# Period schedule of the value projections across the attention quads

A Trainium2 kernel in raw Bass, reviewed for correctness before it was run.

## The reference

~~~python
import numpy as np
import jax
import jax.numpy as jnp
def _softmax(x, axis=-1):
    return jax.nn.softmax(x, axis=axis)
def _gelu(x):
    return jax.nn.gelu(x, approximate=True)
def _silu(x):
    return jax.nn.silu(x)
def _sigmoid(x):
    return jax.nn.sigmoid(x)
def _layernorm(x, axis=-1, eps=1e-05):
    m = jnp.mean(x, axis=axis, keepdims=True)
    v = jnp.var(x, axis=axis, keepdims=True)
    return (x - m) / jnp.sqrt(v + eps)
def _scatter_add(tgt, idx, src, axis=0):
    return tgt.at[idx].add(src)
def _segment_sum(src, seg, n):
    return jax.ops.segment_sum(src, seg, n)
kernel_name = 'mk_pixart_seq_d1_seqx_r4_915f68'
def setup_inputs(seed: int=0):
    np.random.seed(seed)
    _w = jnp.asarray
    def _rec_inputs():
        import jax
        import jax.numpy as jnp
        _rk = jax.random.key(seed)
        x = -0.0005207 + 1.001 * jax.random.normal(jax.random.fold_in(_rk, 1), (4, 512, 256), jnp.float32)
        _lenS = 512 - jax.random.randint(jax.random.fold_in(_rk, 7), (4,), 0, max(1, 512 // 4) + 1, jnp.int32)
        _lenS2 = 512 - jax.random.randint(jax.random.fold_in(_rk, 8), (4,), 0, max(1, 512 // 4) + 1, jnp.int32)
        cond_1024 = 0.000887014 + 1.03683 * jax.random.normal(jax.random.fold_in(_rk, 11), (4, 256), jnp.float32)
        _ctx_768P = jax.random.normal(jax.random.fold_in(_rk, 12), (4, 16, 192), jnp.float32)
        _ctx_768c = jax.random.dirichlet(jax.random.fold_in(_rk, 512), 0.3 * jnp.ones((16,), jnp.float32), (4, 512))
        _ctx_768t = jnp.einsum('bsk,bkd->bsd', _ctx_768c, _ctx_768P)
        _ctx_768t = _ctx_768t * jax.lax.rsqrt(jnp.mean(jnp.square(_ctx_768t)) + 1e-12) * 0.953939
        ctx_768 = 0.000599585 + 1.00006 * (_ctx_768t + 0.3 * jax.random.normal(jax.random.fold_in(_rk, 612), (4, 512, 192), jnp.float32))
        return (x, cond_1024, ctx_768)
    x, cond_1024, ctx_768 = _rec_inputs()
    def _L0_xcond_setup():
        import jax, jax.numpy as jnp
        import numpy as np
        B, N, M = (2, 256, 128)
        D, H, DH = (256, 16, 64)
        MID = H * DH
        DC = 192
        MULT = 4
        EPS = 1e-05
        def _ln(x, w, b):
            mu = jnp.mean(x, -1, keepdims=True)
            var = jnp.mean((x - mu) ** 2, -1, keepdims=True)
            return (x - mu) * jax.lax.rsqrt(var + EPS) * w + b
        def _sincos(n, d):
            inv = 1.0 / 10000.0 ** (jnp.arange(0, d, 2, dtype=jnp.float32) / d)
            ang = jnp.arange(n, dtype=jnp.float32)[:, None] * inv[None, :]
            return (jnp.sin(ang), jnp.cos(ang))
        def _rope(x, sin, cos):
            s = sin[None, None]
            c = cos[None, None]
            xe = x[..., ::2]
            xo = x[..., 1::2]
            re = xe * c - xo * s
            ro = xe * s + xo * c
            return jnp.stack((re, ro), axis=-1).reshape(x.shape)
        def _heads(t):
            b, n, _ = t.shape
            return t.reshape(b, n, H, DH).transpose(0, 2, 1, 3)
        def _attn(xq, ctx, wq, wkv, wo, bo):
            q = _heads(xq @ wq)
            k, v = jnp.split(ctx @ wkv, 2, axis=-1)
            k = _heads(k)
            v = _heads(v)
            sq, cq = _sincos(q.shape[2], DH)
            sk, ck = _sincos(k.shape[2], DH)
            q = _rope(q, sq, cq)
            k = _rope(k, sk, ck)
            sim = jnp.einsum('bhnd,bhmd->bhnm', q, k) * DH ** (-0.5)
            a = jax.nn.softmax(sim, axis=-1)
            o = jnp.einsum('bhnm,bhmd->bhnd', a, v)
            o = o.transpose(0, 2, 1, 3).reshape(xq.shape[0], xq.shape[1], MID)
            return o @ wo + bo
        def _adaln(x, c, lw, lb, gw, gb, bw, bb):
            g = (c @ gw + gb)[:, None, :]
            bt = (c @ bw + bb)[:, None, :]
            return _ln(x, lw, lb) * (1.0 + g) + bt
        ks = jax.random.split(jax.random.key(seed), 24)
        s = 0.02
        inp = {'x': jax.random.normal(ks[0], (B, N, D), jnp.float32), 'cond': jax.random.normal(ks[1], (B, D), jnp.float32), 'context': jax.random.normal(ks[2], (B, M, DC), jnp.float32), 'ln1_w': jnp.ones((D,), jnp.float32), 'ln1_b': jnp.zeros((D,), jnp.float32), 'g1_w': jax.random.normal(ks[3], (D, D), jnp.float32) * s, 'g1_b': jnp.zeros((D,), jnp.float32), 'b1_w': jax.random.normal(ks[4], (D, D), jnp.float32) * s, 'b1_b': jnp.zeros((D,), jnp.float32), 'ln2_w': jnp.ones((D,), jnp.float32), 'ln2_b': jnp.zeros((D,), jnp.float32), 'g2_w': jax.random.normal(ks[5], (D, D), jnp.float32) * s, 'g2_b': jnp.zeros((D,), jnp.float32), 'b2_w': jax.random.normal(ks[6], (D, D), jnp.float32) * s, 'b2_b': jnp.zeros((D,), jnp.float32), 'sa_wq': jax.random.normal(ks[7], (D, MID), jnp.float32) * s, 'sa_wkv': jax.random.normal(ks[8], (D, 2 * MID), jnp.float32) * s, 'sa_wo': jax.random.normal(ks[9], (MID, D), jnp.float32) * s, 'sa_bo': jnp.zeros((D,), jnp.float32), 'ca_lnc_w': jnp.ones((DC,), jnp.float32), 'ca_lnc_b': jnp.zeros((DC,), jnp.float32), 'ca_wq': jax.random.normal(ks[10], (D, MID), jnp.float32) * s, 'ca_wkv': jax.random.normal(ks[11], (DC, 2 * MID), jnp.float32) * s, 'ca_wo': jax.random.normal(ks[12], (MID, D), jnp.float32) * s, 'ca_bo': jnp.zeros((D,), jnp.float32), 'ff_w1': jax.random.normal(ks[13], (D, MULT * D), jnp.float32) * s, 'ff_b1': jnp.zeros((MULT * D,), jnp.float32), 'ff_w2': jax.random.normal(ks[14], (MULT * D, D), jnp.float32) * s, 'ff_b2': jnp.zeros((D,), jnp.float32)}
        return inp
    _L0_xcond_all = _L0_xcond_setup()
    _L0_xcond_in = {k: v for k, v in _L0_xcond_all.items() if k in ('ln1_w', 'ln1_b', 'g1_w', 'g1_b', 'b1_w', 'b1_b', 'ln2_w', 'ln2_b', 'g2_w', 'g2_b', 'b2_w', 'b2_b', 'sa_wq', 'sa_wkv', 'sa_wo', 'sa_bo', 'ca_lnc_w', 'ca_lnc_b', 'ca_wq', 'ca_wkv', 'ca_wo', 'ca_bo', 'ff_w1', 'ff_b1', 'ff_w2', 'ff_b2')}
    del _L0_xcond_all
    return {'x': x, 'cond_1024': cond_1024, 'ctx_768': ctx_768, 'L0_xcond_ln1_w': _L0_xcond_in['ln1_w'], 'L0_xcond_ln1_b': _L0_xcond_in['ln1_b'], 'L0_xcond_g1_w': _L0_xcond_in['g1_w'], 'L0_xcond_g1_b': _L0_xcond_in['g1_b'], 'L0_xcond_b1_w': _L0_xcond_in['b1_w'], 'L0_xcond_b1_b': _L0_xcond_in['b1_b'], 'L0_xcond_ln2_w': _L0_xcond_in['ln2_w'], 'L0_xcond_ln2_b': _L0_xcond_in['ln2_b'], 'L0_xcond_g2_w': _L0_xcond_in['g2_w'], 'L0_xcond_g2_b': _L0_xcond_in['g2_b'], 'L0_xcond_b2_w': _L0_xcond_in['b2_w'], 'L0_xcond_b2_b': _L0_xcond_in['b2_b'], 'L0_xcond_sa_wq': _L0_xcond_in['sa_wq'], 'L0_xcond_sa_wkv': _L0_xcond_in['sa_wkv'], 'L0_xcond_sa_wo': _L0_xcond_in['sa_wo'], 'L0_xcond_sa_bo': _L0_xcond_in['sa_bo'], 'L0_xcond_ca_lnc_w': _L0_xcond_in['ca_lnc_w'], 'L0_xcond_ca_lnc_b': _L0_xcond_in['ca_lnc_b'], 'L0_xcond_ca_wq': _L0_xcond_in['ca_wq'], 'L0_xcond_ca_wkv': _L0_xcond_in['ca_wkv'], 'L0_xcond_ca_wo': _L0_xcond_in['ca_wo'], 'L0_xcond_ca_bo': _L0_xcond_in['ca_bo'], 'L0_xcond_ff_w1': _L0_xcond_in['ff_w1'], 'L0_xcond_ff_b1': _L0_xcond_in['ff_b1'], 'L0_xcond_ff_w2': _L0_xcond_in['ff_w2'], 'L0_xcond_ff_b2': _L0_xcond_in['ff_b2']}
def reference(x, cond_1024, ctx_768, L0_xcond_ln1_w, L0_xcond_ln1_b, L0_xcond_g1_w, L0_xcond_g1_b, L0_xcond_b1_w, L0_xcond_b1_b, L0_xcond_ln2_w, L0_xcond_ln2_b, L0_xcond_g2_w, L0_xcond_g2_b, L0_xcond_b2_w, L0_xcond_b2_b, L0_xcond_sa_wq, L0_xcond_sa_wkv, L0_xcond_sa_wo, L0_xcond_sa_bo, L0_xcond_ca_lnc_w, L0_xcond_ca_lnc_b, L0_xcond_ca_wq, L0_xcond_ca_wkv, L0_xcond_ca_wo, L0_xcond_ca_bo, L0_xcond_ff_w1, L0_xcond_ff_b1, L0_xcond_ff_w2, L0_xcond_ff_b2):
    import jax
    import jax.numpy as jnp
    def _L0_xcond_ref(x, cond, context, ln1_w, ln1_b, g1_w, g1_b, b1_w, b1_b, ln2_w, ln2_b, g2_w, g2_b, b2_w, b2_b, sa_wq, sa_wkv, sa_wo, sa_bo, ca_lnc_w, ca_lnc_b, ca_wq, ca_wkv, ca_wo, ca_bo, ff_w1, ff_b1, ff_w2, ff_b2):
        import jax, jax.numpy as jnp
        import numpy as np
        B, N, M = (2, 256, 128)
        D, H, DH = (256, 16, 64)
        MID = H * DH
        DC = 192
        MULT = 4
        EPS = 1e-05
        def _ln(x, w, b):
            mu = jnp.mean(x, -1, keepdims=True)
            var = jnp.mean((x - mu) ** 2, -1, keepdims=True)
            return (x - mu) * jax.lax.rsqrt(var + EPS) * w + b
        def _sincos(n, d):
            inv = 1.0 / 10000.0 ** (jnp.arange(0, d, 2, dtype=jnp.float32) / d)
            ang = jnp.arange(n, dtype=jnp.float32)[:, None] * inv[None, :]
            return (jnp.sin(ang), jnp.cos(ang))
        def _rope(x, sin, cos):
            s = sin[None, None]
            c = cos[None, None]
            xe = x[..., ::2]
            xo = x[..., 1::2]
            re = xe * c - xo * s
            ro = xe * s + xo * c
            return jnp.stack((re, ro), axis=-1).reshape(x.shape)
        def _heads(t):
            b, n, _ = t.shape
            return t.reshape(b, n, H, DH).transpose(0, 2, 1, 3)
        def _attn(xq, ctx, wq, wkv, wo, bo):
            q = _heads(xq @ wq)
            k, v = jnp.split(ctx @ wkv, 2, axis=-1)
            k = _heads(k)
            v = _heads(v)
            sq, cq = _sincos(q.shape[2], DH)
            sk, ck = _sincos(k.shape[2], DH)
            q = _rope(q, sq, cq)
            k = _rope(k, sk, ck)
            sim = jnp.einsum('bhnd,bhmd->bhnm', q, k) * DH ** (-0.5)
            a = jax.nn.softmax(sim, axis=-1)
            o = jnp.einsum('bhnm,bhmd->bhnd', a, v)
            o = o.transpose(0, 2, 1, 3).reshape(xq.shape[0], xq.shape[1], MID)
            return o @ wo + bo
        def _adaln(x, c, lw, lb, gw, gb, bw, bb):
            g = (c @ gw + gb)[:, None, :]
            bt = (c @ bw + bb)[:, None, :]
            return _ln(x, lw, lb) * (1.0 + g) + bt
        attn_in = _adaln(x, cond, ln1_w, ln1_b, g1_w, g1_b, b1_w, b1_b)
        x = _attn(attn_in, attn_in, sa_wq, sa_wkv, sa_wo, sa_bo) + x
        cross_in = _adaln(x, cond, ln1_w, ln1_b, g1_w, g1_b, b1_w, b1_b)
        ctx_n = _ln(context, ca_lnc_w, ca_lnc_b)
        x = _attn(cross_in, ctx_n, ca_wq, ca_wkv, ca_wo, ca_bo) + x
        ffn_in = _adaln(x, cond, ln2_w, ln2_b, g2_w, g2_b, b2_w, b2_b)
        h = jax.nn.gelu(ffn_in @ ff_w1 + ff_b1, approximate=False)
        x = h @ ff_w2 + ff_b2 + x
        return x
    x = _L0_xcond_ref(x, cond_1024, ctx_768, L0_xcond_ln1_w, L0_xcond_ln1_b, L0_xcond_g1_w, L0_xcond_g1_b, L0_xcond_b1_w, L0_xcond_b1_b, L0_xcond_ln2_w, L0_xcond_ln2_b, L0_xcond_g2_w, L0_xcond_g2_b, L0_xcond_b2_w, L0_xcond_b2_b, L0_xcond_sa_wq, L0_xcond_sa_wkv, L0_xcond_sa_wo, L0_xcond_sa_bo, L0_xcond_ca_lnc_w, L0_xcond_ca_lnc_b, L0_xcond_ca_wq, L0_xcond_ca_wkv, L0_xcond_ca_wo, L0_xcond_ca_bo, L0_xcond_ff_w1, L0_xcond_ff_b1, L0_xcond_ff_w2, L0_xcond_ff_b2)
    return x
_drawn_inputs = setup_inputs
def setup_inputs(seed=0):
    import zlib
    import numpy as np
    out = dict(_drawn_inputs(seed))
    spreads = {'L0_xcond_ln1_w': (1.0, 0.6),
     'L0_xcond_ln1_b': (0.0, 0.384),
     'L0_xcond_g1_b': (0.0, 0.8),
     'L0_xcond_b1_b': (0.0, 0.358),
     'L0_xcond_ln2_w': (1.0, 0.6),
     'L0_xcond_ln2_b': (0.0, 0.618),
     'L0_xcond_g2_b': (0.0, 0.693),
     'L0_xcond_b2_b': (0.0, 0.764),
     'L0_xcond_sa_bo': (0.0, 0.1),
     'L0_xcond_ca_lnc_w': (1.0, 0.6),
     'L0_xcond_ca_lnc_b': (0.0, 0.531),
     'L0_xcond_ca_bo': (0.0, 0.1),
     'L0_xcond_ff_b1': (0.0, 0.271),
     'L0_xcond_ff_b2': (0.0, 0.1)}
    factors = {'L0_xcond_g1_w': 7.83, 'L0_xcond_sa_wq': 8.0, 'L0_xcond_ca_wq': 8.0}
    for name, (base, spread) in spreads.items():
        noise = np.random.default_rng([zlib.crc32(name.encode()), seed]).standard_normal(out[name].shape)
        drawn = base * np.exp(spread * noise) if base else spread * noise
        out[name] = jnp.asarray(drawn.astype(out[name].dtype))
    for name, factor in factors.items():
        out[name] = (out[name] * factor).astype(out[name].dtype)
    return out
~~~

## The kernel before

This version deadlocked:

~~~text
DeadlockException: Deadlock detected!
simulate(): machine quiescent with 6 timeline(s) still parked — deadlock:
  core 0 I-111: parked on SemWait { wait: SyncWait { sync_type: semaphore, id: 129, ant_name: Some("rotated"), wait_mode: sem_ge_imm, wait_value: Some(9), wait_reg: None }, receive_overhead_ns: 0 }
  core 0 I-1221: parked on SemWait { wait: SyncWait { sync_type: semaphore, id: 128, ant_name: Some("roped"), wait_mode: sem_ge_imm, wait_value: Some(10), wait_reg: None }, receive_overhead_ns: 8 }
  core 0 I-12722: parked on SemWait { wait: SyncWait { sync_type: semaphore, id: 127, ant_name: Some("projected"), wait_mode: sem_ge_imm, wait_value: Some(9), wait_reg: None }, receive_overhead_ns: 11 }
  core 0 I-2404: parked on SemWait { wait: SyncWait { sync_type: semaphore, id: 141, ant_name: Some("averaged"), wait_mode: sem_ge_imm, wait_value: Some(4), wait_reg: None }, receive_overhead_ns: 8 }
  core 0 I-2407: parked on DeviceAcquire { device: Engine { engine: Activation, component: WAIT_STAGE }, role: OTHER, parts: DeviceParts { mask: 65535, mode: 0 } }
  core 0 I-5069: parked on SemWait { wait: SyncWait { sync_type: semaphore, id: 137, ant_name: Some("v_kept"), wait_mode: sem_ge_imm, wait_value: Some(2), wait_reg: None }, receive_overhead_ns: 12 }
  Core 0: PE waits for ACT, ACT waits for PE.
[cut]
~~~

Parts that the change does not touch are left out, as marked.

~~~python
import concourse.bass as bass
from concourse import mybir
from contextlib import ExitStack
F32 = mybir.dt.float32
F32R = mybir.dt.float32r
ALU = mybir.AluOpType
ACT = mybir.ActivationFunctionType
AX = mybir.AxisListType
NB = 4
N = 512
TT = N // 128
D = 256
KT = D // 128
DC = 192
CK = DC // KT
DH = 64
H = 16
NP = H // 2
FF = 4 * D
FT = FF // 128
EPS = 1e-5
QKV = 3 * 128
WQKV = KT * QKV
WPACK = WQKV + D
PAIRS = 2 * NP * NB
QUADS = PAIRS // 2
FIRST = -4
JOBS = 2 * QUADS
SCALE = DH ** -0.5
LOADS = (5, 7)
def build(nc, x_d, ctx_d, pack_d, cond_d, ada_d, cols_d, ctxln_d, rows_d, w1_d, w2_d, rope_d, out_d):
    stack = ExitStack()
    with stack:
        attention_only = ExitStack()
        def sb(name, shape, dt=F32, where=stack):
            return where.enter_context(nc.sbuf_tensor(name, shape, dt))
        def sem(name):
            return stack.enter_context(nc.semaphore(name))
        x = sb("x", [128, NB, TT, D])
        xn_hi = sb("xn_hi", [128, NB, KT, N], F32R)
        xn_lo = sb("xn_lo", [128, NB, KT, N], F32R)
        ident = sb("ident", [128, 128])
        zero = sb("zero", [128, 1])
        cols = sb("cols", [128, 8 * KT + FT])
        cond = sb("cond", [128, KT, NB])
        ada_scale = sb("ada_scale", [128, 2, KT, NB])
        ada_shift = sb("ada_shift", [128, 2, KT, NB])
        ada_g1 = sb("ada_g1", [128, 2, KT, NB])
        ada_gb = sb("ada_gb", [128, 2, KT, NB])
        bias_rows = sb("bias_rows", [128, 3, D])
        stats = sb("stats", [128, TT, 6])
        mean_var = sb("mean_var", [128, TT, 2])
        rstd = sb("rstd", [128, TT])
        var_eps = sb("var_eps", [128, TT])
        newton = sb("newton", [128, TT])
        centre = sb("centre", [128, TT])
        z = sb("z", [128, TT, D])
        def asb(name, shape, dt=F32):
            return sb(name, shape, dt, attention_only)
        ctx_hi = asb("ctx_hi", [128, NB, KT, N], F32R)
        ctx_lo = asb("ctx_lo", [128, NB, KT, N], F32R)
        w_raw = asb("w_raw", [128, 4, 2 * D])
        tmp = asb("tmp", [128, 2, 2, N])
        lo = asb("lo", [128, 4, 2, N], F32R)
        hi = asb("hi", [128, 2, 2, N], F32R)
        w_hi = asb("w_hi", [128, 4, 2 * D], F32R)
        w_lo = asb("w_lo", [128, 4, 2 * D], F32R)
        rope = asb("rope", [128, 2, N])
        eo = asb("eo", [128, 2, N])
        v = asb("v", [128, 2, TT, D])
        probs = asb("probs", [128, TT, 2, N])
        acc = asb("acc", [128, 2, 2, N])
        neg_max = asb("neg_max", [128, 2, 2, TT])
        max_rows = asb("max_rows", [128, N], F32R)
        pick = asb("pick", [128, 128], F32R)
        ones = asb("ones", [128, DH])
        av = asb("av", [128, N])
        inv = asb("inv", [128, N])
        o_hi = asb("o_hi", [128, 2, N], F32R)
        o_lo = asb("o_lo", [128, 2, N], F32R)
        ctx_in = asb("ctx_in", [128, TT, DC])
        ctx_ln = asb("ctx_ln", [CK, 2, KT])
        attention_only.close()
        w1_hi = sb("w1_hi", [128, KT, FF], F32R)
        w1_lo = sb("w1_lo", [128, KT, FF], F32R)
        w2_hi = sb("w2_hi", [128, FT, D], F32R)
        w2_lo = sb("w2_lo", [128, FT, D], F32R)
        w1_raw = sb("w1_raw", [128, KT, FF])
        w2_raw = sb("w2_raw", [128, FT, D])
        hid = sb("hid", [128, 4, N])
        hid_hi = sb("hid_hi", [128, 4, N], F32R)
        hid_lo = sb("hid_lo", [128, 4, N], F32R)
        ada_w = probs[:, 0:2, :, :].rearrange("p m k d -> p (m k d)")\
            .rearrange("p (m k d) -> p m k d", m=4, k=KT)
        rope_rows = acc[:, 0, 0, 0:2 * TT * 32].rearrange("p (s t f) -> p s t f", s=2, t=TT)
        y = z.rearrange("p t d -> p (t d)").rearrange("p (r n) -> p r n", r=2)
        raw_qk = lo.bitcast(F32)
        ps = stack.enter_context(nc.psum_tensor("ps", [128, 8, N], F32))
        def v_ps(u, r):
            return ps[:, (3 if u == QUADS - 1 else 5) + r, :]
        def sum_ps(g):
            return ps[:, 6 if g == PAIRS - 1 else 0, :]
        av_ps = ps[:, 1, :]
        job_ps = (ps[:, 3, :], ps[:, 4, :])
        side_ps = (ps[:, 5, :], ps[:, 6, :])
        last_ps = (ps[:, 7, :], ps[:, 6, :])
        def ln_ps(n, r):
            return ps[:, (6 if n >= LAST - 1 else 2, 7)[r], :]
        def score_ps(i):
            return ps[:, 2 * (i % 2):2 * (i % 2) + 2, :]
        def peak_ps(i):
            return ps[:, 4 + 2 * (i % 2):6 + 2 * (i % 2), :]
        ada_in = sem("ada_in")
        ada2_in = sem("ada2_in")
        cols_in = sem("cols_in")
        rope_in = sem("rope_in")
        rows_in = sem("rows_in")
        x_in = [sem(f"x_in{b}") for b in range(NB)]
        ctx_loaded = sem("ctx_loaded")
        const_ready = sem("const_ready")
        ada_mm = sem("ada_mm")
        ada_step = sem("ada_step")
        rope_wide = sem("rope_wide")
        rope_turned = sem("rope_turned")
        rope_kept = sem("rope_kept")
        ln_step = sem("ln_step")
        ln_guess = sem("ln_guess")
        ln_newton = sem("ln_newton")
        ln_rows = sem("ln_rows")
        ln_turned = sem("ln_turned")
        ln_scaled = sem("ln_scaled")
        ln_split = sem("ln_split")
        biased = sem("biased")
        w_loaded = sem("w_loaded")
        w_high = sem("w_high")
        w_split = sem("w_split")
        projected = sem("projected")
        roped = sem("roped")
        rotated = sem("rotated")
        landed = sem("landed")
        qk_high = sem("qk_high")
        qk_low = sem("qk_low")
        peaked = sem("peaked")
        maxed = sem("maxed")
        max_landed = sem("max_landed")
        v_projected = sem("v_projected")
        v_kept = sem("v_kept")
        scored = sem("scored")
        exped = sem("exped")
        added = sem("added")
        averaged = sem("averaged")
        av_kept = sem("av_kept")
        summed = sem("summed")
        logged = sem("logged")
        guessed = sem("guessed")
        corrected = sem("corrected")
        inverted = sem("inverted")
        o_ready = sem("o_ready")
        o_high = sem("o_high")
        o_low = sem("o_low")
        o_projected = sem("o_projected")
        o_added = sem("o_added")
        ffw_loaded = sem("ffw_loaded")
        ffw2_loaded = sem("ffw2_loaded")
        ffw_high = sem("ffw_high")
        ffw_split = sem("ffw_split")
        hid_mm = sem("hid_mm")
        hid_ready = sem("hid_ready")
        hid_rounded = sem("hid_rounded")
        hid_split = sem("hid_split")
        y_step = sem("y_step")
        y_added = sem("y_added")
        stored = sem("stored")
        X, C = 0, 1
        order = [(X, b, 0) for b in range(NB)]
        order += [(C, b, 0) for b in range(NB)]
        order += [(X, b, 0) for b in range(NB)]
        order += [(X, b, 1) for b in range(NB)]
        LAST = len(order) - 1
        def norm_of(kind, sublayer, b):
            return NB + b if kind == C else (b, 2 * NB + b, 3 * NB + b)[sublayer]
        norm_at = {n: (2 * n - 5, 2 * n - 5, 2 * n - 5, True) for n in range(1, NB)}
        for b in range(NB):
            norm_at[norm_of(C, 0, b)] = (5 + 4 * b, 6 + 4 * b, 7 + 4 * b, False)
            p = QUADS - 5 + 2 * b
            norm_at[norm_of(X, 1, b)] = (p, p, p, True)
        norm_at[norm_of(X, 2, 0)] = (PAIRS - 5, PAIRS - 5, PAIRS - 4, True)
        norm_at[norm_of(X, 2, 1)] = (PAIRS - 3, PAIRS - 3, PAIRS - 2, True)
        norm_at[norm_of(X, 2, 2)] = (PAIRS - 1, None, None, False)
        stats_in = {at[0]: n for n, at in norm_at.items()}
        rows_in_period = {at[1]: n for n, at in norm_at.items()}
        turned_in = {at[2]: n for n, at in norm_at.items()}
        low_in = {at[2] + 1: n for n, at in norm_at.items() if at[2]}
        bias_in = {at[0] + 3: n for n, at in norm_at.items() if at[1] is not None and order[n][0] == X}
        bias_in.pop(PAIRS - 2)
        bias_in[PAIRS - 1] = norm_of(X, 2, 0)
        v_in = {2 * u - 1: u for u in range(1, QUADS - 1)}
        v_in[PAIRS - 4] = QUADS - 1
        STATS = 2 * TT + 1
        STEPS = 6
        ADA_STEPS = 4 * KT
        split_in = {8 * w + dp: (w + 1, m) for w in range(NP - 1) for m, dp in enumerate((3, 4, 6, 9))}
        def source(n):
            kind, b, _ = order[n]
            return (x[:, b, :, :], 128) if kind == X else (ctx_in[:, :, :], CK)
        def quad(u):
            w, b = divmod(u, NB)
            return w, b, w // (NP // 2)
        def is_pair(g):
            return 0 <= g < PAIRS
        def is_quad(u):
            return 0 <= u < QUADS
        def is_job(j):
            return 0 <= j < JOBS
        def loads_until(w):
            return 16 * sum(LOADS[i // (NP // 2)] for i in range(w + 1))
        def refine_rstd(eng, n):
            eng.wait_ge(ln_guess, 2 * n + 2)
            eng.tensor_tensor(newton[:, :], rstd[:, :], rstd[:, :], ALU.mult).then_inc(ln_newton, 1)
            eng.wait_ge(ln_newton, STEPS * n + 1)
            eng.tensor_tensor(newton[:, :], newton[:, :], var_eps[:, :], ALU.mult).then_inc(ln_newton, 1)
            eng.wait_ge(ln_newton, STEPS * n + 2)
            eng.tensor_scalar(newton[:, :], newton[:, :], -0.5, 1.5, ALU.mult, ALU.add).then_inc(ln_newton, 1)
            eng.wait_ge(ln_newton, STEPS * n + 3)
            eng.tensor_tensor(rstd[:, :], newton[:, :], rstd[:, :], ALU.mult).then_inc(ln_newton, 1)
            eng.wait_ge(ln_newton, STEPS * n + 4)
            eng.tensor_tensor(newton[:, :], mean_var[:, :, 0], rstd[:, :], ALU.mult).then_inc(ln_newton, 1)
            eng.wait_ge(ln_newton, STEPS * n + 5)
            eng.tensor_scalar(centre[:, :], newton[:, :], -1.0, None, ALU.mult).then_inc(ln_newton, 1)
        def norm_split(eng, n, r):
            kind, b, _ = order[n]
            rows = source(n)[1]
            high, low = (xn_hi, xn_lo) if kind == X else (ctx_hi, ctx_lo)
            eng.wait_ge(ln_scaled, 2 * n + r + 1)
            eng.tensor_tensor(low[0:rows, b, r, :], y[0:rows, r, :], high[0:rows, b, r, :], ALU.subtract)\
               .then_inc(ln_split, 1)
        def low_weights(eng, w, m):
            eng.wait_ge(w_high, 4 * w + m + 1)
            if m < 2:
                for kt in range(KT):
                    c = slice(kt * D, (kt + 1) * D)
                    split = eng.tensor_tensor(w_lo[:, m, c].rearrange("p (e a f) -> p e a f", e=2, a=4),
                                              w_raw[:, m, c].rearrange("p (a e f) -> p e a f", e=2, a=4),
                                              w_hi[:, m, c].rearrange("p (e a f) -> p e a f", e=2, a=4),
                                              ALU.subtract)
                split.then_inc(w_split, 1)
            else:
                eng.tensor_tensor(w_lo[:, m, :], w_raw[:, m, :], w_hi[:, m, :], ALU.subtract)\
                   .then_inc(w_split, 1)
        block = stack.enter_context(nc.Block())
        @block.sync
        def _(sp):
            def load_weights(w):
                raw = w_raw.rearrange("p m (k a c) -> p m k a c", k=KT, a=2)
                for a in range(2):
                    pack = pack_d[2 * w + a]
                    if w < NP // 2:
                        for kt in range(KT):
                            sp.dma_start(raw[:, 0:3, kt, a, :],
                                         pack[:, kt * QKV:(kt + 1) * QKV].rearrange("p (m c) -> p m c", m=3))\
                              .then_inc(w_loaded, 16)
                    else:
                        sp.dma_start(raw[:, 0, :, a, :], pack[:, 0:KT * 128].rearrange("p (k c) -> p k c", k=KT))\
                          .then_inc(w_loaded, 16)
                        for kt in range(KT):
                            at = KT * 128 + kt * 256
                            sp.dma_start(raw[0:CK, 1:3, kt, a, :],
                                         pack[0:CK, at:at + 256].rearrange("p (m c) -> p m c", m=2))\
                              .then_inc(w_loaded, 16)
                sp.dma_start(w_raw[:, 3, :].rearrange("p (a c) -> p a c", a=2),
                             pack_d[2 * w:2 * w + 2, :, WQKV:WPACK].rearrange("a p c -> p a c"))\
                  .then_inc(w_loaded, 16)
            def load_ctx(b):
                sp.dma_start(ctx_in[:, :, :], ctx_d[b].rearrange("(t p) d -> p t d", p=128)).then_inc(ctx_loaded, 16)
            def land(j):
                u, k = divmod(j, 2)
                sp.wait_ge(rotated, 2 * j + 1)
                for a in range(2):
                    g = 2 * u + a
                    if g >= 4:
                        sp.wait_ge(scored, 4 * (g - 4) + 4)
                    for e in range(2):
                        if a == 0 and e == 1:
                            sp.wait_ge(rotated, 2 * j + 2)
                        for h in range(2):
                            rows = DH * h + 32 * e
                            at = 32 * (2 * a + h)
                            sp.dma_start(raw_qk[rows:rows + 32, g % 4, k, :], eo[at:at + 32, e, :])\
                              .then_inc(landed, 16)
            def land_max(g):
                sp.wait_ge(maxed, 4 * g + 4)
                if g == 0:
                    sp.wait_ge(const_ready, 6)
                else:
                    sp.wait_ge(scored, 4 * (g - 1) + 4)
                for h in range(2):
                    sp.dma_start(max_rows[DH * h:DH * h + 1, :].bitcast(F32), neg_max[:, g % 2, h, :])\
                      .then_inc(max_landed, 16)
            sp.dma_start(x[:, 0, :, :], x_d[0].rearrange("(t p) d -> p t d", p=128)).then_inc(x_in[0], 16)
            load_weights(0)
            for b in range(1, NB):
                sp.dma_start(x[:, b, :, :], x_d[b].rearrange("(t p) d -> p t d", p=128)).then_inc(x_in[b], 16)
            load_ctx(0)
            for p in range(FIRST, PAIRS):
                if is_pair(p + 1):
                    land_max(p + 1)
                if is_job(p + 4):
                    land(p + 4)
                if p % 8 == 1 and p // 8 < NP - 1:
                    w = p // 8
                    sp.wait_ge(w_split, 4 * w + 4)
                    load_weights(w + 1)
                n = rows_in_period.get(p)
                if n is not None and order[n][0] == C and order[n][1] + 1 < NB:
                    sp.wait_ge(ln_rows, TT * (n + 1))
                    load_ctx(order[n][1] + 1)
                if p == PAIRS - 6:
                    sp.wait_ge(w_split, 4 * NP)
                    sp.dma_start(w1_raw[:, :, :], w1_d).then_inc(ffw_loaded, 16)
                if p == PAIRS - 4:
                    sp.wait_ge(rotated, 2 * JOBS)
                    sp.dma_start(w2_raw[:, :, :], w2_d).then_inc(ffw2_loaded, 16)
            for b in range(NB):
                sp.wait_ge(y_added, b + 1)
                sp.dma_start(out_d[b].rearrange("(t p) d -> p t d", p=128), x[:, b, :, :]).then_inc(stored, 16)
            sp.wait_ge(stored, 16 * NB)
        @block.gpsimd
        def _(pool):
            pool.memset(ident[:, :], 0.0).then_inc(const_ready, 1)
            pool.memset(zero[:, :], 0.0).then_inc(const_ready, 1)
            pool.memset(pick[:, :].bitcast(F32), 1.0).then_inc(const_ready, 1)
            pool.memset(max_rows[:, :].bitcast(F32), 0.0).then_inc(const_ready, 1)
            pool.memset(ones[:, :], 1.0).then_inc(const_ready, 1)
            pool.wait_ge(const_ready, 5)
            pool.affine_select(out=ident[:, :], in_=ident[:, :], compare_op=ALU.not_equal, fill=1.0,
                               base=0, pattern=[[-1, 128]], channel_multiplier=1).then_inc(const_ready, 1)
            def add_probs(g, i):
                if i == 1:
                    pool.wait_ge(exped, 4 * g + 2)
                    if g > 1:
                        pool.wait_ge(summed, g - 1)
                    elif g == 0:
                        pool.wait_ge(rope_wide, 2)
                    pool.tensor_tensor(acc[:, g % 2, :, :], probs[:, 0, :, :], probs[:, 1, :, :], ALU.add)\
                        .then_inc(added, 1)
                else:
                    pool.wait_ge(exped, 4 * g + i + 1)
                    pool.wait_ge(added, 3 * g + i - 1)
                    pool.tensor_tensor(acc[:, g % 2, :, :], acc[:, g % 2, :, :], probs[:, i, :, :], ALU.add).then_inc(added, 1)
            def rotate(j):
                pool.wait_ge(roped, 2 * j + 2)
                if j > 0:
                    pool.wait_ge(landed, 128 * j)
                else:
                    pool.wait_ge(rope_turned, 1)
                pool.tensor_tensor(eo[:, 0, :], tmp[:, 0, 0, :], tmp[:, 1, 1, :], ALU.subtract).then_inc(rotated, 1)
                pool.tensor_tensor(eo[:, 1, :], tmp[:, 0, 1, :], tmp[:, 1, 0, :], ALU.add).then_inc(rotated, 1)
            def add_bias(n):
                b = order[n][1]
                sublayer = sum(1 for kind, _, _ in order[:n] if kind == X) // NB
                pool.wait_ge(ln_rows, TT * (n + 1))
                pool.tensor_tensor(x[:, b, :, :], x[:, b, :, :],
                                   bias_rows[:, sublayer, :].unsqueeze(1).broadcast_to([128, TT, D]),
                                   ALU.add).then_inc(biased, 1)
            def period(p):
                if p in low_in:
                    norm_split(pool, low_in[p], 0)
                    norm_split(pool, low_in[p], 1)
                if is_pair(p):
                    add_probs(p, 1)
                    add_probs(p, 2)
                n = stats_in.get(p)
                if n is not None and norm_at[n][3]:
                    refine_rstd(pool, n)
                if is_pair(p):
                    add_probs(p, 3)
                if n is not None and not norm_at[n][3]:
                    refine_rstd(pool, n)
                if p in split_in:
                    low_weights(pool, *split_in[p])
                if p in bias_in:
                    add_bias(bias_in[p])
                if is_job(p + 4):
                    rotate(p + 4)
            pool.wait_ge(rows_in, 16)
            add_bias(0)
            for p in range(FIRST, PAIRS):
                period(p)
            add_bias(LAST - 2)
            for n in (LAST - 1, LAST):
                norm_split(pool, n, 0)
                norm_split(pool, n, 1)
                add_bias(n)
        @block.scalar
        def _(act):
            act.preload_act_table_set("natural_log_exp_and_others")
            act.dma_start(cond[:, :, :], cond_d).then_inc(ada_in, 16)
# ... lines 398 to 483 left out
            def split_ffw(m, c):
                cut = slice(c * N, (c + 1) * N)
                if m == 0:
                    act.wait_ge(v_projected, 2 * QUADS)
                    act.wait_ge(ffw_loaded, 16)
                    high, raw = w1_hi.rearrange("p k f -> p (k f)"), w1_raw.rearrange("p k f -> p (k f)")
# ... lines 490 to 493 left out
            def period(p):
# ... lines 495 to 517 left out
                if turned is not None and not turned_late:
                    norm(turned, 0)
                    norm(turned, 1)
                if p in v_in:
                    keep_v(v_in[p], 0)
                if turned_late:
                    norm(turned, 0)
                if p in v_in:
                    keep_v(v_in[p], 1)
                if turned_late:
                    norm(turned, 1)
# ... lines 529 to 583 left out
        def _(pe):
# ... lines 585 to 646 left out
            def project_out(u, r):
                w = quad(u)[0]
                if r == 0:
                    pe.wait_ge(o_low, 2 * u + 2)
                    pe.wait_ge(w_split, 4 * w + 4)
                out = last_ps[r] if u == QUADS - 1 else side_ps[r]
                for t in range(2):
                    cut = slice((2 * r + t) * 128, (2 * r + t + 1) * 128)
# ... lines 655 to 659 left out
            def side_free(p, r):
                u = p // 2
                if p % 2 == 0 and is_quad(u - 1):
                    pe.wait_ge(o_added, 2 * (u - 1) + r + 1)
                if p in v_in:
                    pe.wait_ge(v_kept, 2 * v_in[p] + r + 1)
            def score(g, kt):
                if kt == 0:
# ... lines 668 to 709 left out
            def total(g):
# ... lines 711 to 713 left out
                else:
                    pe.wait_ge(o_added, 2 * (QUADS - 1))
                for h in range(2):
                    mm = pe.matmul(sum_ps(g)[DH * h:DH * h + DH, :], ones[:, :], acc[:, g % 2, h, :], start=True, stop=True)
# ... lines 718 to 730 left out
            def period(p):
# ... lines 732 to 749 left out
                if is_job(p + 4):
                    project(p + 4)
                if p in v_in:
                    project_v(v_in[p], 0)
                if at_once:
                    norm(n, 0)
                    norm(n, 1)
                if p in v_in:
                    project_v(v_in[p], 1)
                if p % 2 == 0 and is_quad(u - 1):
                    project_out(u - 1, 0)
# ... lines 761 to 769 left out
            def mlp(b):
# ... lines 771 to 807 left out
                if b == 0:
                    pe.wait_ge(ffw_split, 8)
                    blocks(0, 1)
                    project_out(QUADS - 1, 0)
                    project_out(QUADS - 1, 1)
                    blocks(1, 4)
                    pe.wait_ge(o_added, 2 * QUADS)
                    norm(LAST - 1, 0)
                    norm(LAST - 1, 1)
# ... lines 817 to 825 left out
            pe.wait_ge(ffw_split, 4)
            pe.wait_ge(o_added, 2 * (QUADS - 1))
            for b in range(NB):
                mlp(b)
        @block.vector
        def _(dve):
# ... lines 832 to 902 left out
            def add_out(u, r):
# ... lines 904 to 907 left out
                rows = x[:, b, 2 * r:2 * r + 2, :]
                out = last_ps[r] if u == QUADS - 1 else side_ps[r]
                dve.tensor_tensor(rows, out.rearrange("p (t d) -> p t d", d=D), rows, ALU.add)\
                   .then_inc(o_added, 1)
# ... lines 912 to 972 left out
            split_hid(0, 2)
            add_out(QUADS - 1, 0)
            add_out(QUADS - 1, 1)
            split_hid(0, 3)
            norm_stats(LAST)
# ... lines 978 to 994 left out
def kernel(**inputs):
# ... lines 996 to 1039 left out
    args = [nc.dram_tensor(n, a.shape, mybir.dt.from_np(a.dtype), kind="ExternalInput").ap()
            for n, a in arrays.items()]
    out = nc.dram_tensor("out", (NB, N, D), F32, kind="ExternalOutput").ap()
# ... lines 1043 to 1045 left out
~~~

## The change

The kernel software-pipelines a transformer block over 64 head pairs, and `v_in` says in which period each quad's value matrix is projected by PE and copied out of PSUM by ACT. The change extends the table to every quad, so the first quad's values are projected in period -1, inside the run-in that begins at `FIRST = -4`. The last quad keeps its own place at `PAIRS - 4`, where the projection jobs have ended. Each quad's values should thus be in SBUF before its first averaging matmul.

~~~diff
--- before.py
+++ after.py
@@ -193,9 +193,9 @@
         low_in = {at[2] + 1: n for n, at in norm_at.items() if at[2]}
         bias_in = {at[0] + 3: n for n, at in norm_at.items() if at[1] is not None and order[n][0] == X}
         bias_in.pop(PAIRS - 2)
         bias_in[PAIRS - 1] = norm_of(X, 2, 0)
-        v_in = {2 * u - 1: u for u in range(1, QUADS - 1)}
+        v_in = {2 * u - 1: u for u in range(QUADS - 1)}
         v_in[PAIRS - 4] = QUADS - 1
         STATS = 2 * TT + 1
         STEPS = 6
         ADA_STEPS = 4 * KT
~~~

## The check

The check is the build for the chip, then a run in the instruction-level simulator with its race detector on. The run must end, and the outputs must be finite and agree with the reference within bounds. The ways it can end:

A. it passes
B. a data race: two accesses to the same memory (SBUF, PSUM or DRAM) that nothing orders, a PSUM bank conflict among them
C. a semaphore race: a wait that different increments can meet, or an increment or clear that is not ordered with a wait and can change what the wait sees
D. deadlock or hang: instructions wait on each other for ever, whether the build finds the cycle, the simulator stops, or the run times out
E. NaN or inf turns up in an output or on the way
F. wrong values: finite, but they differ from the reference by more than the check allows
G. a read of memory that was never written or still holds another tile's data, or an access out of bounds
H. the build refuses the kernel: no space, an operand or instruction that the hardware rules do not allow, or a check of the builder such as low-precision accumulation
I. the chip stops the program with an error

## The review, before the run

**Old stall.** NB = 4 and NP = 8 give PAIRS = 64, QUADS = 32 and JOBS = 64. The old table held quads 1 to 30 at periods 1 to 59, plus quad 31 at period 60. Quad 0 was absent.

The report fits that. One timeline waits for `v_kept` 2, which is the value quad 0 should supply, and another waits for `averaged` 4, which is pair 0. The waits for `projected` 9, `roped` 10 and `rotated` 9 all concern job 4, so the engines had reached period 0. No other independent blockage shows up to there.

**Counts after the change.** The keys are -1, 1, ..., 59 and 60, with values 0 to 31, each once and in ascending order. Both engines walk periods from -4, so key -1 is reached.
- Two projections per quad make 64, which is what `act.wait_ge(v_projected, 2 * QUADS)` demands. The old table could give only 62.
- `pe.wait_ge(v_kept, 2 * v_in[p] + r + 1)` counts from quad 0, so its values now match: 1 and 2 at period -1, 63 and 64 at period 60.
- A second projection of quad 0 in the omitted preamble would spoil these totals. The old stall at `v_kept` 2 argues against one.

**Order inside period -1.** Norm 2 is turned there, since `2 * n - 5` is -1. PE issues `project(3)`, then `project_v(0, 0)`, the two norm halves if `at_once` holds, then `project_v(0, 1)`. ACT handles the norm, and `keep_v` under the same `v_in` test. Period 1 has the same shape with norm 3 and quad 1, so -1 is not a new combination. In `side_free`, `p % 2` is 1 for -1, so the `o_added` branch is skipped.

**Inputs of quad 0.** It needs batch 0's normalised rows, which jobs 0 and 1 already use, and weight slice 0's third matrix. Later slices split that matrix at `8 * w + 6`, one period before use. Slice 0 lies outside `split_in` and must be split in omitted preamble code. If that split sat behind job 4 on an engine, PE would block again. This is a residual deadlock risk.

**PSUM.** Quad 0 uses banks 5 and 6. Norm 2 uses 2 and 7, and job 3 uses 3 and 4. Peaks use 4 to 7, so pair 0's peak reads must precede the projection, and `v_kept` must precede pair 1's peaks. `side_free` supplies the second wait, provided the omitted period body calls it as it does for later odd periods.

**SBUF.** `v` has two slots. Averaging of pair g appears to fall in period g, so quad 2 reuses slot 0 at period 3, after pairs 0 and 1. Quad 31 reuses slot 1 at period 60, after pair 59. The FFN weights that reuse the context buffers' space are guarded by the `v_projected` total, now reachable.

**Other counts checked.** `LOADS` of 5 and 7 match the DMAs in `load_weights`. `land` issues eight DMAs per job, which matches `landed` at 128 per job. Six Newton increments match `STEPS`. `acc` reuse waits for `summed`, and pair 0 waits for `rope_wide` because `rope_rows` aliases `acc`.

**Least trust.** Period 60 carries `project_v(31, ...)` and `project_out(29, ...)` together, so quad 31 moves to banks 3 and 4. Bank 4 belongs to half r = 1, yet the next even peak covers banks 4 and 5. If only `side_free(60, 0)` guards that peak, it asks for `v_kept` 63, not 64. Bank 3 also lies under odd score tiles. The guarding lines are omitted, and the previous version never ran that far, so a bank race is the main alternative.

**Numerics, shapes and build.** Only a schedule key is added; no shape, dtype or allocation changes. The old version built, and SBUF use is about 201 KiB per partition. The hi/lo float32r splits are untouched.

A 0.61, B 0.13, C 0.04, D 0.11, E 0.01, F 0.06, G 0.02, H 0.01, I 0.01

Forecast: A

## The result

The version failed with a data race.

~~~text
PsumBankConflict: PSUM bank conflict (core 0): PE WRITE(ps) and the earlier Activation READ(ps) both use PSUM bank 4, partitions 0-31, and nothing orders them: the earlier instruction is Activation instruction #801 and engine PE is only synchronized with Activation instructions through #800. Two engines may not access one 2048-byte PSUM bank within the same 32-partition quadrant at the same time, reads included and whether or not their bytes overlap (here partitions 0-127 on Activation and 0-127 on PE): the bank is one single-ported RAM per partition and the hardware does not arbitrate. On trn2 the NEFF runs to completion and NRT reports TRAINIUM_NC_ERROR_TYPE_PSUM_COLLISION (NRT_EXEC_COMPLETED_WITH_ERR, code 1004), a colliding read can return corrupted data and a colliding Activation or DVE write is mostly dropped; measured for every pairing of a PE write, an Activation read or write and a DVE read or write in one block, clean across quadrants and across banks. Order the two with a semaphore wait, or put them on different banks. (neuron-cc's scheduler fences such pairs, in a pass concourse does not run; Tile serializes the accesses to each PSUM bank.)
Prior Instruction I-4647 : ACT TensorCopy wait:S[averaged]>=240 out=[dt.float32@v_set+1536:[[2048, 128], [1, 512]]] in=[dt.float32@ps_set+2048:[[4096, 128], [1, 512]]]  update:S[v_kept]++1
Current Instruction I-11723 :  PE Matmult wait:S[v_kept]>=63 out=[dt.float32@ps_set+2048:[[4096, 128], [1, 512]]] in=[dt.float32r@hi_set+512:[[2048, 64], [1, 512]], dt.float32r@hi_set:[[2048, 64], [4, 128]]] start_tensor_calc=True stop_tensor_calc=True tile_size=(64, 128) tile_position=(0, 0) 
~~~

## The repair

A later version passed the same check. Against the failing version:

~~~diff
--- before.py
+++ after.py
@@ -656,19 +656,19 @@
                         c = slice(a * D, (a + 1) * D)
                         mm = parts(out[:, t * D:(t + 1) * D], o_hi[:, a, cut], o_lo[:, a, cut],
                                    w_hi[:, 3, c], w_lo[:, 3, c], a == 0, a == 1)
                 mm.then_inc(o_projected, 1)
             def side_free(p, r):
                 u = p // 2
                 if p % 2 == 0 and is_quad(u - 1):
                     pe.wait_ge(o_added, 2 * (u - 1) + r + 1)
                 if p in v_in:
-                    pe.wait_ge(v_kept, 2 * v_in[p] + r + 1)
+                    pe.wait_ge(v_kept, 2 * v_in[p] + (2 if v_in[p] == QUADS - 1 else r + 1))
             def score(g, kt):
                 if kt == 0:
                     pe.wait_ge(qk_low, g + 1)
                     pe.wait_ge(max_landed, 32 * (g + 1))
                     if g > 0:
                         pe.wait_ge(av_kept, g)
                     if g > 1:
                         pe.wait_ge(o_low, g - 1)
                 if kt == 1 and g - 1 in turned_in:
~~~

## Why

**Bank and count.** `v_ps` puts the halves of a value projection in banks 5 and 6 for every quad except the last. For `u == QUADS - 1`, quad 31, it returns banks 3 and 4. `v_in[PAIRS - 4] = QUADS - 1` places that quad in period 60.

The guard is `side_free`. Its failing line is `pe.wait_ge(v_kept, 2 * v_in[p] + r + 1)`. For p = 60 this asks for 63 when r = 0 and 64 when r = 1. For the ordinary quads half r sits in bank 5 + r. `peak_ps` uses banks 4 and 5 for even indices and 6 and 7 for odd ones, so r = 0 frees the even peak tile and r = 1 the odd one. Quad 31 breaks that pairing: its half r = 1 is in bank 4, which belongs to the even tile.

**The two instructions.** Activation reads `ps_set+2048`. A bank is 512 fp32, so this is bank 4. It writes `v_set+1536`, which is slot 1 of `v` (from 1024) plus 512, the upper half of an odd quad. The wait `averaged` >= 240 is four per pair for 60 pairs. This is the r = 1 copy of quad 31, and its increment brings `v_kept` to 64.

The PE matmul also writes `ps_set+2048`. It reads 64 partitions of `hi` with a column step of 4 from offset 0, which fits the first head and first row group of an even peak tile. Its wait is `v_kept` >= 63, exactly the value of `side_free(60, 0)`.

**Order of events.** Activation copies half 0 out of bank 3, and `v_kept` becomes 63. PE may now start the even peak in bank 4. Activation's next copy is still to read bank 4, and only its completion gives 64. The tool says the same: PE is synchronized through Activation #800 and the read is #801.

**The part of the change.** The added key for quad 0 is not the defect. It brings the number of value copies to 64, and with it the program ran past the old stall. `v_ps`, the entry for period 60 and `side_free` were there before; the earlier version stopped too soon to reach period 60.

**The repair.** The single changed expression is `2 * v_in[p] + (2 if v_in[p] == QUADS - 1 else r + 1)`. For quad 31 it asks for 64 whichever r is passed, and for all other quads it leaves the value as it was. So only the r = 0 wait of period 60 changes, from 63 to 64. The increment to 64 is attached to the copy that reads bank 4, so PE's write now comes after that read. This is a real ordering, not a way to quiet the checker, and the repaired version passed. For PE writes issued after this wait bank 3 is covered too, since 64 implies 63.

**Not settled.** The calls of `side_free` are left out above, so their exact place in the PE period is inferred from the wait value on the reported matmul. The pair number is not printed. Moving quad 31 to other banks is another conceivable cure, not run.

## On a chip

Yes, if the two accesses overlap in time, or if PE's write lands before the read, in which case the copy would take in peak scores with no error. For an overlap, the Trainium skill's page "PSUM — Partial Sum Buffer" says a TensorE write and a ScalarE access on one bank and quadrant are not arbitrated, raise `PSUM_COLLISION` (status 1004), and leave a colliding read with mostly wrong data. Here that would be values of the last quad copied wrongly into `v`. Nothing shown ran this kernel on a chip, so how often they would overlap is unknown.

## The review in hindsight

The review named the cause and chose another letter. Its "Least trust" paragraph moves quad 31 to banks 3 and 4, sees that bank 4 belongs to half r = 1 while the even peak covers banks 4 and 5, and says of the guard: "it asks for `v_kept` 63, not 64." That is the fault, with the right numbers.

The step that went wrong was the weighing. The review made it conditional, "If only `side_free(60, 0)` guards that peak", and gave B 0.13 against 0.61 for A, which leans on some other line supplying the missing order. The printed lines could not exclude such a line, but they spoke against it. The other branch of `side_free` waits for `o_added` of half r, and `side_ps[r]` is bank 5 + r. So r there names the peak tile that shares that bank, and the same helper gives the `v_kept` wait the same pairing. `v_ps` breaks the pairing for the last quad, and `side_free` had no case for it.

The review's PSUM paragraph treated quad 0, where the pairing holds, and rested on a proviso. Its remark that the previous version never ran that far was a reason for more weight on B. Its counts for the added key held: the old stall was gone.

## What to carry to other kernels

When one iteration is given different PSUM banks from the rest, recompute every guard that pairs a half or index with a bank; a wait count that is right for the usual banks can be one short for the special case. When a change removes a deadlock, the code behind the old stall may run for the first time, so check the last trips as new code. Order PSUM accesses by bank and quadrant, and wait for an increment that covers the very copy that reads the bank.
